# Causal masking of the row-max pass moved from the tensor engine to a fused add-and-max on the vector engine

A Trainium2 kernel in raw Bass, reviewed for correctness before it was run.

## The reference

~~~python
import numpy as np
import jax
import jax.numpy as jnp
def _softmax(x, axis=-1):
    return jax.nn.softmax(x, axis=axis)
def _gelu(x):
    return jax.nn.gelu(x, approximate=True)
def _silu(x):
    return jax.nn.silu(x)
def _sigmoid(x):
    return jax.nn.sigmoid(x)
def _layernorm(x, axis=-1, eps=1e-05):
    m = jnp.mean(x, axis=axis, keepdims=True)
    v = jnp.var(x, axis=axis, keepdims=True)
    return (x - m) / jnp.sqrt(v + eps)
def _scatter_add(tgt, idx, src, axis=0):
    return tgt.at[idx].add(src)
def _segment_sum(src, seg, n):
    return jax.ops.segment_sum(src, seg, n)
kernel_name = 'mk_seq_postln_d1_jaxref_r4_e8e808'
def setup_inputs(seed: int=0):
    np.random.seed(seed)
    _w = jnp.asarray
    def _L0_attn_setup():
        import jax, jax.numpy as jnp
        import numpy as np
        N_EMBD = 256
        N_HEAD = 16
        HEAD_SIZE = 64
        LN_EPS = 0.001
        key = jax.random.key(seed)
        ks = jax.random.split(key, 7)
        B, S, D, H, E = (4, 512, N_EMBD, N_HEAD, HEAD_SIZE)
        x = jax.random.normal(ks[0], (B, S, D), dtype=jnp.float32)
        scale = 1.0 / np.sqrt(D)
        Wq = jax.random.normal(ks[1], (H, D, E), dtype=jnp.float32) * scale
        Wk = jax.random.normal(ks[2], (H, D, E), dtype=jnp.float32) * scale
        Wv = jax.random.normal(ks[3], (H, D, E), dtype=jnp.float32) * scale
        Wo = jax.random.normal(ks[4], (H * E, D), dtype=jnp.float32) * scale
        gamma = jnp.ones((D,), dtype=jnp.float32)
        beta = jnp.zeros((D,), dtype=jnp.float32)
        return {'x': x, 'Wq': Wq, 'Wk': Wk, 'Wv': Wv, 'Wo': Wo, 'gamma': gamma, 'beta': beta}
    _L0_attn_in = _L0_attn_setup()
    def _L0_ffn_setup():
        import jax, jax.numpy as jnp
        import numpy as np
        DIM = 256
        HIDDEN = 768
        SCALE = 1.0 / 127.0
        def _dequant(w_int, dtype):
            return w_int.astype(dtype) * jnp.asarray(SCALE, dtype)
        key = jax.random.key(seed)
        k_x, k_g, k_u, k_d = jax.random.split(key, 4)
        x = jax.random.normal(k_x, (4, 512, DIM), dtype=jnp.float32)
        w_gate = jax.random.randint(k_g, (HIDDEN, DIM), -127, 128, dtype=jnp.int32)
        w_up = jax.random.randint(k_u, (HIDDEN, DIM), -127, 128, dtype=jnp.int32)
        w_down = jax.random.randint(k_d, (DIM, HIDDEN), -127, 128, dtype=jnp.int32)
        return {'x': x, 'w_gate': w_gate, 'w_up': w_up, 'w_down': w_down}
    _L0_ffn_in = _L0_ffn_setup()
    _d = {'L0_attn_x': _L0_attn_in['x'], 'L0_attn_Wq': _L0_attn_in['Wq'], 'L0_attn_Wk': _L0_attn_in['Wk'], 'L0_attn_Wv': _L0_attn_in['Wv'], 'L0_attn_Wo': _L0_attn_in['Wo'], 'L0_attn_gamma': _L0_attn_in['gamma'], 'L0_attn_beta': _L0_attn_in['beta'], 'L0_ffn_w_gate': _L0_ffn_in['w_gate'], 'L0_ffn_w_up': _L0_ffn_in['w_up'], 'L0_ffn_w_down': _L0_ffn_in['w_down']}
    _x0 = _d['L0_attn_x']
    _d['L0_attn_x'] = jax.random.normal(jax.random.fold_in(jax.random.key(seed), 1), (4, 1024, 256), dtype=_x0.dtype)
    del _x0
    return _d
def reference(L0_attn_x, L0_attn_Wq, L0_attn_Wk, L0_attn_Wv, L0_attn_Wo, L0_attn_gamma, L0_attn_beta, L0_ffn_w_gate, L0_ffn_w_up, L0_ffn_w_down):
    def _L0_attn_ref(x, Wq, Wk, Wv, Wo, gamma, beta):
        import jax, jax.numpy as jnp
        import numpy as np
        N_EMBD = 256
        N_HEAD = 16
        HEAD_SIZE = 64
        LN_EPS = 0.001
        B, S, D = x.shape
        H, _, E = Wq.shape
        q = jnp.einsum('bsd,hde->bhse', x, Wq)
        k = jnp.einsum('bsd,hde->bhse', x, Wk)
        v = jnp.einsum('bsd,hde->bhse', x, Wv)
        scores = jnp.einsum('bhse,bhte->bhst', q, k)
        causal = jnp.tril(jnp.ones((S, S), dtype=bool))
        scores = jnp.where(causal, scores / jnp.sqrt(jnp.float32(E)), jnp.float32(-jnp.inf))
        attn = jax.nn.softmax(scores, axis=-1)
        out = jnp.einsum('bhst,bhte->bhse', attn, v)
        heads = out.transpose(0, 2, 1, 3).reshape(B, S, H * E)
        y = x + heads @ Wo
        mu = jnp.mean(y, axis=-1, keepdims=True)
        var = jnp.mean(jnp.square(y - mu), axis=-1, keepdims=True)
        y = (y - mu) * jax.lax.rsqrt(var + LN_EPS) * gamma + beta
        return y
    def _L0_ffn_ref(x, w_gate, w_up, w_down):
        import jax, jax.numpy as jnp
        import numpy as np
        DIM = 256
        HIDDEN = 768
        SCALE = 1.0 / 127.0
        def _dequant(w_int, dtype):
            return w_int.astype(dtype) * jnp.asarray(SCALE, dtype)
        wg = _dequant(w_gate, x.dtype)
        wu = _dequant(w_up, x.dtype)
        wd = _dequant(w_down, x.dtype)
        gate = jnp.einsum('bsd,hd->bsh', x, wg)
        up = jnp.einsum('bsd,hd->bsh', x, wu)
        h = jax.nn.silu(gate) * up
        return jnp.einsum('bsh,dh->bsd', h, wd)
    x = L0_attn_x
    x = _layernorm(x + _L0_attn_ref(x, L0_attn_Wq, L0_attn_Wk, L0_attn_Wv, L0_attn_Wo, L0_attn_gamma, L0_attn_beta), axis=-1)
    x = _layernorm(x + _L0_ffn_ref(x, L0_ffn_w_gate, L0_ffn_w_up, L0_ffn_w_down), axis=-1)
    return x
_drawn_inputs = setup_inputs
def setup_inputs(seed=0):
    import zlib
    import numpy as np
    out = dict(_drawn_inputs(seed))
    spreads = {'L0_attn_gamma': (1.0, 0.2), 'L0_attn_beta': (0.0, 0.1)}
    factors = {}
    for name, (base, spread) in spreads.items():
        noise = np.random.default_rng([zlib.crc32(name.encode()), seed]).standard_normal(out[name].shape)
        drawn = base * np.exp(spread * noise) if base else spread * noise
        out[name] = jnp.asarray(drawn.astype(out[name].dtype))
    for name, factor in factors.items():
        out[name] = (out[name] * factor).astype(out[name].dtype)
    return out
~~~

## The kernel before

This version passed the check below.

Parts that the change does not touch are left out, as marked.

~~~python
import concourse.bass as bass
from concourse import mybir
from collections import namedtuple
from contextlib import ExitStack
F32 = mybir.dt.float32
F32R = mybir.dt.float32r
BF16 = mybir.dt.bfloat16
I32 = mybir.dt.int32
ALU = mybir.AluOpType
ACT = mybir.ActivationFunctionType
AX = mybir.AxisListType
P = 128
B, S, D = 4, 1024, 256
H, E = 16, 64
HID = 768
KD = D // P
QH = 4
NQ = H // QH
NIT = B * NQ
TT = S // P
CH = 512
NH6 = HID // P
LN_EPS_ATTN = 1e-3
LN_EPS = 1e-5
SCALE = float(E) ** -0.5
WSCALE = 1.0 / 127.0
MASKED = -1e30
STEPS = [(i, c) for c in range(S // CH) for i in range(4 * (c + 1))]
NS = len(STEPS)
NST = QH * NS
CHUNKS = [(j, c) for j in range(TT) for c in range(j // 4 + 1)]
NC = len(CHUNKS)
NMX = QH * (NC + 1)
LAG = 3
RING = 4
# ... lines 36 to 38 left out
RING_ORDER = ([("c", 0, k) for k in range(NC)] + [("t", 0, 0)] + [("c", 1, k) for k in range(NC)]
              + [("c", 2, 0), ("t", 1, 0)] + [("c", 2, k) for k in range(1, NC)]
              + [("c", 3, k) for k in range(3)] + [("t", 2, 0)] + [("c", 3, k) for k in range(3, NC)] + [("t", 3, 0)])
RING_AT = {e: n for n, e in enumerate(RING_ORDER)}
MAX_AT = {s: (2 + s // NS, s % NS) for s in range(2 * NS)}
MAX_NEXT_AT = {36 + k: k for k in range(NC)}
MAX1_BY_PROJ, MAX1_BY_V = [[0], [1], [2], [3]], [[4], [5, 6, 7], [8, 9], [10, 11]]
MAXT_AT = {1: 1, 14: 2, 26: 3}
WO_AT = [2, 3, 5, 6]
PROJ_AT = [27, 28, 30, 32]
STAGE_AT = [5, 11, 17, 20]
COPY_AT = {12 * n + 7: (n, 0) for n in range(QH)} | {12 * n + 15: (n, 1) for n in range(QH - 1)}
RECIP_AT = {12 * n + 20: n for n in range(QH - 1)}
NORM_AT = 40
def tail_at(ln1, ln1r, ln1n, aff, add, ln2r, x1, tr, rounds, ln3):
    return dict(LN1=ln1, LN1R=ln1r, LN1N=ln1n, AFF=aff, ADD=add, LN2R=ln2r, X1=x1, TR=tr, X1S=tr + 1,
                UP=rounds, GATE=[a + 1 for a in rounds], HS=[a + 2 for a in rounds], DOWN=[a + 5 for a in rounds],
                Y2=[a + 6 for a in rounds], LN3=ln3, LN3R=ln3 + 1, OUT=ln3 + 2)
STEADY = tail_at(0, 1, 2, 4, 5, 6, 8, 12, [14, 21, 35], 42)
LAST_A = tail_at(0, 1, 2, 4, 5, 6, 8, 12, [14, 21, 28], 35)
LAST_B = tail_at(1, 2, 3, 5, 7, 8, 10, 27, [28, 35, 42], 48)
TAIL_LAG = NQ + 1
XTRA = NIT - TAIL_LAG
LO_VECTOR = 3
Tail = namedtuple("Tail", "yt xt x1h x1l th hh hl st mv rs bk")
def build(nc, xT, x, wqkv, wo, wg, wu, wd, gamma, beta, out, yscr, rscr):
    ctx = ExitStack()
    with ctx:
        def sb(name, shape, dt=F32):
            return ctx.enter_context(nc.sbuf_tensor(name, shape, dt))
        def sem(name):
            return ctx.enter_context(nc.semaphore(name))
        raw = sb("raw", [P, S])
        xh, xl = sb("xh", [P, KD, S], F32R), sb("xl", [P, KD, S], F32R)
        WC = 3 * QH * E
        wh, wl = sb("wh", [P, KD, WC], F32R), sb("wl", [P, KD, WC], F32R)
        Q1, Q2 = sb("Q1", [P, QH, S], F32R), sb("Q2", [P, QH, S], F32R)
        K1, K2 = sb("K1", [P, QH, S], F32R), sb("K2", [P, QH, S], F32R)
        VW = 3 * E
        VH, VL = sb("VH", [P, TT, 2, VW], F32R), sb("VL", [P, TT, 2, VW], F32R)
        pe_ = sb("probs", [P, 2, CH])
        ph, pl = sb("probs_hi", [P, RING, CH], F32R), sb("probs_lo", [P, RING, CH], F32R)
        HT = sb("heads_T", [P, 2, S])
        rsum = sb("row_sums", [P, S])
        RB = sb("recip_bc", [P, S])
        S64, R64 = sb("sums64", [E, S // E]), sb("recip64", [E, S // E])
        mp = sb("max_part", [P, 2, NC])
        M8 = sb("neg_max8", [TT, 2, P], F32R)
        WoS = sb("wo_quad", [P, 2, D])
        y = sb("y", [P, TT, D])
        Wg, Wu, Wd = sb("w_gate", [P, KD, HID], F32R), sb("w_up", [P, KD, HID], F32R), sb("w_down", [P, NH6, D], F32R)
        y_tail, x_tail = sb("y_tail", [P, 2, D]), sb("x_tail", [P, 2, D])
        x1h, x1l = sb("x1T_hi", [P, KD, 2 * P], F32R), sb("x1T_lo", [P, KD, 2 * P], F32R)
        th, hh, hl = sb("tanh_h", [P, 2, 2 * P]), sb("h_hi", [P, 2, 2 * P], F32R), sb("h_lo", [P, 2, 2 * P], F32R)
        th_x = sb("tanh_extra", [P, 2, 2 * P])
        gm, bt = sb("gamma_bc", [P, D]), sb("beta_bc", [P, D])
        st, mv, rs = sb("bn_st", [P, NQ + 1, 2, 6]), sb("mean_var", [P, NQ + 1, 2, 2]), sb("rstd", [P, NQ + 1, 2])
        halves, eps_attn, eps_ln = sb("minus_half", [P, 2]), sb("eps_attn", [P, 2]), sb("eps_ln", [P, 2])
        carrier = sb("carrier", [1, 1])
        identf, identb = sb("ident_f", [P, P]), sb("ident_b", [P, P], BF16)
        maskS = sb("mask_keys_free", [P, P], BF16)
        maskT = sb("mask_queries_free", [P, 2 * P], BF16)
        mraw = th[:, :, :].rearrange("p a b -> p (a b)")
        bank = [ctx.enter_context(nc.psum_tensor(f"bank{i}", [P, CH], F32)) for i in range(8)]
        misc, mxb, stb, pvb = bank[0:2], bank[2:4], bank[4:6], bank[6:8]
        def tail_set(g, bufs, bk):
            return Tail(*bufs, st[:, g, :, :], mv[:, g, :, :], rs[:, g, :], bk)
        def carved(X, n):
            flat = X[:, :, :].rearrange("p a b -> p (a b)")
            return [flat[:, CH * k:CH * k + CH].rearrange("p (a b) -> p a b", a=2) for k in range(n)]
        def halved(X):
            return [X[:, CH * k:CH * k + CH].rearrange("p (a b) -> p a b", a=2) for k in range(2)]
        T = [tail_set(0, [y_tail, x_tail, x1h, x1l, th, hh, hl], misc)]
        xts = [*halved(rsum), y_tail]
        ths = [pe_[:, 0, :].rearrange("p (a b) -> p a b", a=2), pe_[:, 1, :].rearrange("p (a b) -> p a b", a=2), th_x]
        for g, (X, bk) in enumerate(((Q1, mxb), (Q2, stb), (K1, pvb))):
            c = carved(X, 4)
            T.append(tail_set(g + 1, [None, xts[g], c[0], c[1], ths[g], c[2], c[3]], bk))
        c = carved(xh, 4)
        T.append(tail_set(NQ, [*halved(raw), c[0], c[1], th_x, c[2], c[3]], mxb))
        EXTRA = NQ
        def rows_of(g, final):
            return y[:, 2 * g:2 * g + 2, :] if final else T[g].yt[:, :, :]
        raw_loaded = sem("raw_loaded")
        qk_dup = [sem("qk_dup0"), sem("qk_dup1")]
        max_row = [sem(f"max_row{n}") for n in range(QH)]
        sums_loaded, recip_stored, recip_bc = sem("sums_loaded"), sem("recip_stored"), sem("recip_bc_loaded")
        wo_loaded, y_stored, y_inited = sem("wo_loaded"), sem("y_stored"), sem("y_inited")
        tail_loaded = [sem(f"tail_loaded{g}") for g in range(NQ + 1)]
        out_stored = sem("out_stored")
        ffn_raw, consts_loaded = sem("ffn_raw_loaded"), sem("consts_loaded")
        const_step, const_b = sem("const_step"), sem("const_bf16")
        buf_init = sem("buffers_initialised")
        ffn_w = sem("ffn_weights_ready")
        raw_hi, raw_split = sem("raw_hi_done"), sem("raw_split_done")
        proj_mm, proj_hi, proj_lo = sem("proj_mm"), sem("proj_hi"), sem("proj_lo")
        v_mm, v_hi, v_lo = sem("v_mm"), sem("v_hi"), sem("v_lo")
        mx_mm, mx_read, mx_comb = sem("max_scores"), sem("max_read"), sem("max_combined")
        st_mm, exp_done, hi_done, pv_mm = sem("scores_mm"), sem("exp_done"), sem("probs_hi_done"), sem("pv_mm")
        lo_dve, lo_pool = sem("probs_lo_vector"), sem("probs_lo_pool")
        ht_copied, recip_done, ht_norm = sem("heads_copied"), sem("recip_done"), sem("heads_normed")
        wo_mm, y_added = sem("wo_mm"), sem("y_added")
        tdve, tpool = [sem(f"tail_dve{g}") for g in range(NQ + 1)], [sem(f"tail_pool{g}") for g in range(NQ + 1)]
        tact, tpe = [sem(f"tail_act{g}") for g in range(NQ + 1)], [sem(f"tail_pe{g}") for g in range(NQ + 1)]
        def started(v):
            assert isinstance(v, int) or v.min_val > 0, "a register's value has to be positive"
            return not isinstance(v, int) or v > 0
        DV = {k: n + 1 for n, k in enumerate(
            ["st1a", "st1b", "mv1a", "mv1b", "n1a", "n1b", "add", "st2a", "st2b", "mv2a", "mv2b", "x1a", "x1b", "x1lo"]
            + [f"{k}{r}" for r in range(3) for k in ("tg", "h", "hh", "y2")]
            + ["st3a", "st3b", "mv3a", "mv3b", "oa", "ob"])}
        PL = {k: n + 1 for n, k in enumerate(
            ["xb", "e1", "r1", "gam", "e2", "r2", "hl0", "hl1", "hl2", "e3", "r3"])}
        AC = {k: n + 1 for n, k in enumerate(["x1hi", "tanh0", "tanh1", "tanh2"])}
        PEC = {k: n + 1 for n, k in enumerate(["tr", "g0", "u0", "d0", "g1", "u1", "d1", "g2", "u2", "d2"])}
        ND, NP, NA, NPE = len(DV), len(PL), len(AC), len(PEC)
# ... lines 155 to 160 left out
        def finals(g):
            return XTRA if g == 0 else 0
        block = ctx.enter_context(nc.Block())
        @block.sync
        def _(sp):
            def bits(ap):
                return ap.bitcast(F32)
            def load_piece(nxt, p, seq_b, quad):
                if started(4 * nxt + p):
                    sp.wait_ge(raw_split, 4 * nxt + p)
                if not isinstance(nxt, int):
                    sp.wait_ge(raw_loaded, 1)
                if p < KD:
# ... lines 174 to 178 left out
            def dup(it, pair):
                a, b = 2 * pair, 2 * pair + 1
                sp.wait_ge(proj_hi, 16 * it + 8 * pair + 4)
                sp.dma_start(bits(Q1[E:P, a, :]), bits(Q1[0:E, a, :])).then_inc(qk_dup[pair], 16)
                sp.dma_start(bits(Q1[0:E, b, :]), bits(Q1[E:P, b, :])).then_inc(qk_dup[pair], 16)
                sp.wait_ge(proj_hi, 16 * it + 8 * pair + 8)
                sp.dma_start(bits(K2[0:E, a, :]), bits(K1[0:E, a, :])).then_inc(qk_dup[pair], 16)
                sp.dma_start(bits(K2[E:P, b, :]), bits(K1[E:P, b, :])).then_inc(qk_dup[pair], 16)
            def max_to_row(it, n):
                if isinstance(it, int) and it == 0:
                    sp.wait_ge(buf_init, 14)
                sp.wait_ge(mx_read, NMX * it + RING_AT["t", n, 0] + 1)
                row = E if n % 2 == 0 else 0
                sp.dma_start(bits(Q2[row:row + 1, n, :]).rearrange("o (j q) -> o j q", j=TT), bits(M8[:, n % 2, :]))\
# ... lines 193 to 218 left out
            def tail_load(tt, g=0):
# ... lines 220 to 226 left out
                x_load(tt, g)
            def tail_store(tt, n, g=0, final=False):
                sp.wait_ge(tdve[g], ND * n + DV["ob"])
                sp.wait_ge(raw_loaded, 1)
                dst = out.rearrange("b (j t p) d -> (b j) p t d", p=P, t=2)[bass.ds(tt, 1)]
                sp.dma_start(dst.rearrange("o p t d -> (o p) t d"), rows_of(g, final)).then_inc(out_stored, 16)
            def iteration(it, first=False, turn=None, tail=False, last=False):
                nxt = it + 1
                if tail:
# ... lines 236 to 301 left out
        def _(pe):
            mm, tr = nc.tensor.matmul, nc.tensor.transpose
            def proj(it, pair, u, first=False, y_at=0, tail=False):
                n = 8 * it + 4 * pair + u
                if pair == 0 and u == 0 and not first:
# ... lines 307 to 320 left out
                for k in range(KD):
                    for t, (a, b) in enumerate(terms):
                        last = mm(misc[u % 2][:, :], a[:, k, col:col + 2 * E], b[:, k, CH * c:CH * c + CH],
                                  start=(k == 0 and t == 0), stop=(k == KD - 1 and t == 2))
                last.then_inc(proj_mm, 1)
            def v_unit(it, u):
                if u < 2:
                    pe.wait_ge(proj_lo, 16 * it + 14 + 2 * u)
                else:
                    pe.wait_ge(v_lo, 8 * it + 2 * u - 2)
                col = 2 * QH * E
                for t in range(2):
                    tok = P * (2 * u + t)
                    n = 0
                    for k in range(KD):
                        for a, b in ((xh, wh), (xl, wh), (xh, wl)):
                            last = mm(misc[u % 2][:, 2 * P * t:2 * P * t + 2 * P], a[:, k, tok:tok + P],
                                      b[:, k, col:col + QH * E], start=(n == 0), stop=(n == 3 * KD - 1))
                            n += 1
                last.then_inc(v_mm, 1)
            def wo_unit(wi, u, alone=False):
                if u == 0:
                    pe.wait_ge(ht_norm, 2 * (wi + 1))
                    pe.wait_ge(wo_loaded, 16 * (wi + 1))
                if u < 2 and not alone:
                    pe.wait_ge(v_lo, 8 * wi + 14 + 2 * u)
                if u >= 2:
                    pe.wait_ge(y_added, 4 * wi + u - 1)
                for t in range(2):
                    tok = P * (2 * u + t)
                    for r in range(2):
                        last = mm(misc[u % 2][:, D * t:D * t + D], HT[:, r, tok:tok + P], WoS[:, r, :],
                                  start=(r == 0), stop=(r == 1))
                last.then_inc(wo_mm, 1)
            def max_chunk(it, n, k):
                e = RING_AT["c", n, k]
                if started(NMX * it + e - 1):
                    pe.wait_ge(mx_read, NMX * it + e - 1)
                j, c = CHUNKS[k]
                width = min(CH, P * (j + 1) - CH * c)
                diag = P * j - CH * c
                masked = diag < CH
                last = mm(mxb[e % 2][:, 0:width], Q1[:, n, P * j:P * j + P], K1[:, n, CH * c:CH * c + width],
                          start=True, stop=not masked)
                if masked:
                    last = mm(mxb[e % 2][:, diag:diag + P], identb[:, :], maskS[:, :], start=False, stop=True)
                last.then_inc(mx_mm, 1)
            def max_transpose(it, n):
                e = RING_AT["t", n, 0]
                pe.wait_ge(mx_read, NMX * it + e - 1)
                pe.wait_ge(mx_comb, QH * it + n + 1)
                tr(mxb[e % 2][0:TT, 0:P], mp[:, n % 2, 0:TT], identf[:, :]).then_inc(mx_mm, 1)
            def scores(it, s):
                n, (i, c) = s // NS, STEPS[s % NS]
                if started(NST * it + s - 1):
                    pe.wait_ge(hi_done, NST * it + s - 1)
                if s % NS == 0:
                    pe.wait_ge(max_row[n], 16 * (it + 1))
                o, lo = step_cols(i, c)
                q0 = CH * c
                mm(stb[s % 2][:, o:CH], K1[:, n, P * i:P * i + P], Q1[:, n, q0 + o:q0 + CH], start=True, stop=False)
                masked = P * i >= q0
                last = mm(stb[s % 2][:, o:CH], K2[:, n, P * i:P * i + P], Q2[:, n, q0 + o:q0 + CH],
                          start=False, stop=not masked)
                if masked:
                    last = mm(stb[s % 2][:, o:lo + P], identb[:, :], maskT[:, P - (lo - o):2 * P],
                              start=False, stop=True)
                last.then_inc(st_mm, 1)
            def pv(it, s):
# ... lines 390 to 394 left out
                o, _ = step_cols(i, c)
                v0 = 0 if n % 2 == 0 else E
                ops = [(VH, ph), (VH, pl), (VL, ph)]
                for t, (a, b) in enumerate(ops):
                    last = mm(pvb[c][:, o:CH], a[:, i, n // 2, v0:v0 + P], b[:, s % RING, o:CH],
                              start=(i == 0 and t == 0), stop=(i == 4 * c + 3 and t == 2))
                last.then_inc(pv_mm, 1)
            def t_transpose(n, g=0, it=None, final=False):
                pe.wait_ge(tdve[g], ND * n + DV["x1b"])
                if it is not None and g == 0:
                    pe.wait_ge(y_added, 4 * it)
                if g == EXTRA:
                    pe.wait_ge(mx_read, NMX * NIT)
                if final and g == 0:
                    pe.wait_ge(y_added, 4 * NIT)
                if final and g == 1:
# ... lines 411 to 455 left out
            def pair_ready(it, pair):
                pe.wait_ge(proj_lo, 16 * it + 8 * pair + 8)
                pe.wait_ge(qk_dup[pair], 64 * (it + 1))
            def iteration(it, first=False, tail=False, last=False):
                nxt = it + 1
                for u in range(4):
# ... lines 462 to 472 left out
                for s in range(NST):
# ... lines 474 to 476 left out
                    if s == LAG:
                        pe.wait_ge(v_lo, 8 * (it + 1))
                    if s in MAXT_AT and MAXT_AT[s] == 1:
                        max_transpose(it, 1)
                    if s in MAX_AT:
                        max_chunk(it, *MAX_AT[s])
                    if s in MAXT_AT and MAXT_AT[s] > 1:
                        max_transpose(it, MAXT_AT[s])
                    if s >= LAG:
                        pv(it, s - LAG)
                    if s in WO_AT and not first:
                        wo_unit(it - 1, WO_AT.index(s))
                    if not last:
                        if s in PROJ_AT:
                            proj(nxt, 0, PROJ_AT.index(s), y_at=4 * it, tail=tail)
                        if s in MAX_NEXT_AT:
                            if MAX_NEXT_AT[s] == 0:
                                pair_ready(nxt, 0)
                            max_chunk(nxt, 0, MAX_NEXT_AT[s])
                    if last:
                        tail_step(XTRA - 1, 0, s, LAST_A, NIT - 1)
                        tail_step(0, EXTRA, s, LAST_B, None)
                    elif tail:
                        tail_step(it - TAIL_LAG, 0, s, STEADY, it)
            for u in range(4):
                proj(0, 0, u, first=True)
            pe.wait_ge(const_b, 3)
            pe.wait_ge(buf_init, 14)
            pair_ready(0, 0)
            for k in range(NC):
                max_chunk(0, 0, k)
            iteration(0, first=True)
            with pe.Fori(1, TAIL_LAG) as it:
                iteration(it)
            with pe.Fori(TAIL_LAG, NIT - 1) as it:
                iteration(it, tail=True)
            iteration(NIT - 1, tail=True, last=True)
            for s in range(NST - LAG, NST):
                pv(NIT - 1, s)
            pe.wait_ge(tdve[0], ND * XTRA)
            for u in range(4):
                wo_unit(NIT - 1, u, alone=True)
            for g in range(NQ):
                t_transpose(finals(g), g, final=True)
            for r in range(3):
# ... lines 522 to 526 left out
        def _(act):
            A = nc.scalar.activation
            def stage(nxt, p):
# ... lines 530 to 533 left out
                if p < KD:
                    A(xh[:, p, :], raw[:, :], ACT.Copy).then_inc(raw_hi, 1)
                else:
                    A(wh[:, p - KD, :], raw[:, 0:WC], ACT.Copy).then_inc(raw_hi, 1)
            def proj_evac(it, pair, u):
# ... lines 539 to 545 left out
                for hd, rows in ((0, slice(0, E)), (1, slice(E, P))):
                    A(dst[rows, 2 * pair + hd, CH * c:CH * c + CH], misc[u % 2][rows, :], ACT.Copy, scale=sc).then_inc(proj_hi, 1)
            def v_evac(it, u):
                act.wait_ge(v_mm, 4 * it + u + 1)
# ... lines 550 to 556 left out
            def exp(it, s):
# ... lines 558 to 561 left out
                act.wait_ge(st_mm, NST * it + s + 1)
                A(pe_[:, s % 2, o:CH], stb[s % 2][:, o:CH], ACT.Exp).then_inc(exp_done, 1)
                if started(NST * it + s - RING + 1):
                    act.wait_ge(pv_mm, NST * it + s - RING + 1)
                A(ph[:, s % RING, o:CH], stb[s % 2][:, o:CH], ACT.Exp).then_inc(hi_done, 1)
            def copy_out(it, n, c):
                act.wait_ge(pv_mm, NST * it + NS * n + (4 if c == 0 else NS))
                if n < 2 and c == 0:
                    if started(4 * it):
# ... lines 571 to 587 left out
            def tail_step(n, g, s, at):
                if s == at["X1S"]:
                    t_x1(n, g)
                if s in at["GATE"]:
                    t_tanh(n, at["GATE"].index(s), g)
            def iteration(it, first=False, tail=False, last=False):
                nxt = it + 1
                for u in range(4):
# ... lines 596 to 631 left out
        def _(dve):
            V = nc.vector
            def proj_rest(it, pair, u):
                c, kind = u % 2, u // 2
                n = 16 * it + 8 * pair + 2 * u
                cols = slice(CH * c, CH * c + CH)
                for hd, rows in ((0, slice(0, E)), (1, slice(E, P))):
                    hx = 2 * pair + hd
                    dve.wait_ge(proj_hi, n + hd + 1)
                    if kind == 0:
                        V.scalar_tensor_tensor(Q2[rows, hx, cols], misc[u % 2][rows, :], SCALE,
                                               Q1[rows, hx, cols].bitcast(F32), ALU.mult, ALU.subtract).then_inc(proj_lo, 1)
                    else:
                        other = slice(E, P) if hd == 0 else slice(0, E)
                        V.tensor_tensor(K1[other, hx, cols], misc[u % 2][rows, :],
                                        K1[rows, hx, cols].bitcast(F32), ALU.subtract).then_inc(proj_lo, 1)
            def v_rest(it, u):
                dve.wait_ge(v_hi, 8 * it + 2 * u + 2)
                for t in range(2):
                    def part(X):
                        return X[:, 2 * u + t, :, :].rearrange("p r (a e) -> p r a e", e=E)[:, :, 0:3:2, :]
                    src = misc[u % 2][:, 2 * P * t:2 * P * t + 2 * P].rearrange("p (r a e) -> p r a e", r=2, a=2)
                    V.tensor_tensor(part(VL), src, part(VH).bitcast(F32), ALU.subtract).then_inc(v_lo, 1)
            def max_chunk(it, n, k):
                e = RING_AT["c", n, k]
                dve.wait_ge(mx_mm, NMX * it + e + 1)
                if k == 0:
                    if started(NMX * it + (RING_AT["t", n - 2, 0] + 1 if n >= 2 else 0)):
                        dve.wait_ge(mx_mm, NMX * it + (RING_AT["t", n - 2, 0] + 1 if n >= 2 else 0))
                j, c = CHUNKS[k]
                width = min(CH, P * (j + 1) - CH * c)
                at = j if c == 0 else TT + j - 4
                V.reduce_max(mp[:, n % 2, at:at + 1], mxb[e % 2][:, 0:width], AX.X).then_inc(mx_read, 1)
                if k == NC - 1:
                    dve.wait_ge(mx_read, NMX * it + e + 1)
                    V.tensor_tensor(mp[:, n % 2, 4:TT], mp[:, n % 2, 4:TT], mp[:, n % 2, TT:NC], ALU.max).then_inc(mx_comb, 1)
            def max_row8(it, n):
                e = RING_AT["t", n, 0]
                dve.wait_ge(mx_mm, NMX * it + e + 1)
                if n >= 2:
                    dve.wait_ge(max_row[n - 2], 16 * (it + 1))
                else:
                    if started(16 * it):
                        dve.wait_ge(max_row[n + 2], 16 * it)
                V.tensor_scalar(M8[:, n % 2, :], mxb[e % 2][0:TT, 0:P], -1.0, None, ALU.mult).then_inc(mx_read, 1)
            def probs_lo(it, s):
                i, c = STEPS[s % NS]
                o, _ = step_cols(i, c)
                dve.wait_ge(hi_done, NST * it + s + 1)
                V.tensor_tensor(pl[:, s % RING, o:CH], pe_[:, s % 2, o:CH], ph[:, s % RING, o:CH].bitcast(F32),
                                ALU.subtract).then_inc(lo_dve, 1)
            def recip(it, n):
                k = QH * it + n
                dve.wait_ge(sums_loaded, 16 * (k + 1))
                if started(16 * k):
                    dve.wait_ge(recip_stored, 16 * k)
                if started(2 * it + n // 2):
                    dve.wait_ge(ht_norm, 2 * it + n // 2)
                V.reciprocal(R64[:, :], S64[:, :]).then_inc(recip_done, 1)
            def y_add(wi, u, seq):
                dve.wait_ge(wo_mm, 4 * wi + u + 1)
                if u == 0:
                    dve.wait_ge(y_inited, 16 * (seq + 1))
                yy = y[:, 2 * u:2 * u + 2, :]
                V.tensor_tensor(yy, misc[u % 2][:, :].rearrange("p (t d) -> p t d", t=2), yy, ALU.add).then_inc(y_added, 1)
            def own(n, key, g):
                dve.wait_ge(tdve[g], ND * n + DV[key])
            def stats(n, x2, keys, g):
                for t in range(2):
# ... lines 701 to 703 left out
                for t in range(2):
                    V.bn_aggr(T[g].mv[:, t, :], T[g].st[:, t, :]).then_inc(tdve[g], 1)
            def normalise(n, key, g=0, final=False):
                dve.wait_ge(tpool[g], NP * n + PL[key])
                x2 = rows_of(g, final)
                for t in range(2):
                    V.tensor_scalar(x2[:, t, :], x2[:, t, :], T[g].mv[:, t, 0:1], T[g].rs[:, t:t + 1], ALU.subtract, ALU.mult).then_inc(tdve[g], 1)
            def t_ln1(n, g=0, final=False):
                if final:
                    dve.wait_ge(y_added, 4 * (NIT - 1) + g + 1)
                else:
                    dve.wait_ge(tail_loaded[g], 32 * (n + 1))
                stats(n, rows_of(g, final), ["st1a", "st1b"], g)
            def t_add(n, g=0, final=False):
                dve.wait_ge(tpool[g], NP * n + PL["gam"])
                V.tensor_tensor(rows_of(g, final), rows_of(g, final), T[g].xt[:, :, :], ALU.add).then_inc(tdve[g], 1)
                own(n, "add", g)
                stats(n, rows_of(g, final), ["st2a", "st2b"], g)
            def t_x1lo(n, g=0):
                dve.wait_ge(tact[g], NA * n + AC["x1hi"])
                V.tensor_tensor(T[g].x1l[:, :, :], T[g].bk[0][:, :].rearrange("p (k n) -> p k n", k=KD),
                                T[g].x1h[:, :, :].bitcast(F32), ALU.subtract).then_inc(tdve[g], 1)
            def t_glu(n, r, g=0):
                dve.wait_ge(tact[g], NA * n + AC[f"tanh{r}"])
                V.scalar_tensor_tensor(T[g].th[:, :, :], T[g].th[:, :, :], 1.0, T[g].bk[0][:, :].rearrange("p (k n) -> p k n", k=2),
                                       ALU.add, ALU.mult).then_inc(tdve[g], 1)
                own(n, f"tg{r}", g)
                V.tensor_tensor(T[g].th[:, :, :], T[g].bk[1][:, :].rearrange("p (k n) -> p k n", k=2), T[g].th[:, :, :], ALU.mult).then_inc(tdve[g], 1)
                own(n, f"h{r}", g)
                V.tensor_copy(T[g].hh[:, :, :], T[g].th[:, :, :]).then_inc(tdve[g], 1)
            def t_y2(n, r, g=0, final=False):
                dve.wait_ge(tpe[g], NPE * n + PEC[f"d{r}"])
                if r:
                    own(n, f"y2{r - 1}", g)
                V.scalar_tensor_tensor(rows_of(g, final), T[g].bk[0][:, :].rearrange("p (t d) -> p t d", t=2), 0.5 * WSCALE ** 3,
                                       rows_of(g, final), ALU.mult, ALU.add).then_inc(tdve[g], 1)
            def t_ln3(n, g=0, final=False):
                own(n, "y22", g)
                stats(n, rows_of(g, final), ["st3a", "st3b"], g)
# ... lines 743 to 745 left out
            def tail_step(n, g, s, at):
# ... lines 747 to 760 left out
                if s == at["OUT"]:
                    normalise(n, "r3", g)
            def iteration(it, first=False, tail=False, last=False):
                nxt = it + 1
                for u in range(4):
# ... lines 766 to 776 left out
                for s in range(NST):
# ... lines 778 to 784 left out
                    if s in MAX_AT:
                        max_chunk(it, *MAX_AT[s])
                    if s in MAXT_AT and MAXT_AT[s] > 1:
                        max_row8(it, MAXT_AT[s])
                    if s in MAX_NEXT_AT and not last:
                        max_chunk(nxt, 0, MAX_NEXT_AT[s])
                    if s % LO_VECTOR == LO_VECTOR - 1:
                        probs_lo(it, s)
                    if s in RECIP_AT:
                        recip(it, RECIP_AT[s])
                    if s - 1 in WO_AT and not first:
                        y_add(it - 1, WO_AT.index(s - 1), (it - 1) // NQ)
                    if not last:
                        if s - 1 in PROJ_AT:
                            proj_rest(nxt, 0, PROJ_AT.index(s - 1))
                    if last:
                        tail_step(XTRA - 1, 0, s, LAST_A)
                        tail_step(0, EXTRA, s, LAST_B)
                    elif tail:
                        tail_step(it - TAIL_LAG, 0, s, STEADY)
                if last:
                    for s in range(NST, LAST_B["OUT"] + 1):
                        tail_y2(0, EXTRA, s, LAST_B)
                        tail_step(0, EXTRA, s, LAST_B)
            V.memset(VH[:, :, :, E:2 * E].bitcast(F32), 1.0).then_inc(buf_init, 1)
            V.memset(VL[:, :, :, E:2 * E].bitcast(F32), 0.0).then_inc(buf_init, 1)
            for pair in range(2):
                a, b = 2 * pair, 2 * pair + 1
                for X in (Q2, K2):
                    V.memset(X[E:P, a, :].bitcast(F32), 0.0).then_inc(buf_init, 1)
                    V.memset(X[0:E, b, :].bitcast(F32), 0.0).then_inc(buf_init, 1)
            dve.wait_ge(buf_init, 10)
            for pair in range(2):
                V.memset(K2[E:E + 1, 2 * pair, :].bitcast(F32), 1.0).then_inc(buf_init, 1)
                V.memset(K2[0:1, 2 * pair + 1, :].bitcast(F32), 1.0).then_inc(buf_init, 1)
            dve.wait_ge(const_step, 8)
            V.tensor_copy(maskT[:, :], mraw[:, 0:2 * P]).then_inc(const_b, 1)
            V.tensor_copy(maskS[:, :], mraw[:, 2 * P:3 * P]).then_inc(const_b, 1)
            V.tensor_copy(identb[:, :], identf[:, :]).then_inc(const_b, 1)
            for u in range(4):
                proj_rest(0, 0, u)
            for k in range(NC):
                max_chunk(0, 0, k)
            iteration(0, first=True)
            with dve.Fori(1, TAIL_LAG) as it:
                iteration(it)
            with dve.Fori(TAIL_LAG, NIT - 1) as it:
                iteration(it, tail=True)
            iteration(NIT - 1, tail=True, last=True)
            recip(NIT - 1, QH - 1)
            for g in range(NQ):
                y_add(NIT - 1, g, B - 1)
                t_ln1(finals(g), g, final=True)
            for g in range(NQ):
                normalise(finals(g), "r1", g, final=True)
            for g in range(NQ):
                t_add(finals(g), g, final=True)
            for g in range(NQ):
# ... lines 843 to 855 left out
        def _(pool):
            G = nc.gpsimd
            def stage(nxt, p):
                pool.wait_ge(raw_hi, 4 * nxt + p + 1)
                if p < KD:
                    G.tensor_tensor(xl[:, p, :], raw[:, :], xh[:, p, :].bitcast(F32), ALU.subtract).then_inc(raw_split, 1)
                else:
                    G.tensor_tensor(wl[:, p - KD, :], raw[:, 0:WC], wh[:, p - KD, :].bitcast(F32), ALU.subtract).then_inc(raw_split, 1)
            def probs_lo(it, s):
# ... lines 865 to 874 left out
            def rstd(n, eps, dkey, ekey, g=0):
                pool.wait_ge(tdve[g], ND * n + DV[dkey])
                G.tensor_tensor(T[g].rs, T[g].mv[:, :, 1:2].rearrange("p t o -> p (t o)"), eps[:, :], ALU.add).then_inc(tpool[g], 1)
                own(n, ekey, g)
                G.tensor_tensor(T[g].rs, T[g].rs, halves[:, :], ALU.pow).then_inc(tpool[g], 1)
            def over_rows(v):
                return v[:, :].rearrange("p (o d) -> p o d", o=1).broadcast_to([P, 2, D])
            def t_xb(n, g=0, loads=None):
# ... lines 883 to 885 left out
                pool.wait_ge(consts_loaded, 32)
                G.tensor_tensor(T[g].xt[:, :, :], T[g].xt[:, :, :], over_rows(bt), ALU.add).then_inc(tpool[g], 1)
            def t_gamma(n, g=0, final=False):
                pool.wait_ge(tdve[g], ND * n + DV["n1b"])
                G.tensor_tensor(rows_of(g, final), rows_of(g, final), over_rows(gm), ALU.mult).then_inc(tpool[g], 1)
# ... lines 891 to 893 left out
            def tail_step(n, g, s, at):
# ... lines 895 to 904 left out
                if s == at["LN3R"]:
                    rstd(n, eps_ln, "mv3b", "e3", g)
            def iteration(it, first=False, tail=False, last=False):
                if not first:
                    norm(it - 1, 1)
# ... lines 910 to 924 left out
            G.memset(identf[:, :], 0.0).then_inc(const_step, 1)
            G.memset(mraw[:, :], 0.0).then_inc(const_step, 1)
            G.memset(halves[:, :], -0.5).then_inc(const_step, 1)
            G.memset(eps_attn[:, :], LN_EPS_ATTN).then_inc(const_step, 1)
# ... lines 929 to 962 left out
def kernel(L0_attn_x, L0_attn_Wq, L0_attn_Wk, L0_attn_Wv, L0_attn_Wo, L0_attn_gamma, L0_attn_beta,
# ... lines 964 to 983 left out
    aps = {k: nc.dram_tensor(k, a.shape, mybir.dt.from_np(a.dtype), kind="ExternalInput").ap() for k, a in arrays.items()}
    out = nc.dram_tensor("out", (B, S, D), F32, kind="ExternalOutput").ap()
    yscr = nc.dram_tensor("y_scratch", (S, D), F32, kind="Internal").ap()
    rscr = nc.dram_tensor("recip_scratch", (QH, S), F32, kind="Internal").ap()
# ... lines 988 to 992 left out
~~~

## The change

The row-max pass drops its identity-times-mask matmul, so each chunk of scores takes a single matmul. The vector engine adds the causal mask and takes the maximum in one `tensor_tensor_reduce`, using a mask widened to 512 columns with zeros before the triangular block. For rows whose keys span two chunks, the first chunk's maximum goes to `part` and becomes the starting value of the second reduction. This also removes the separate combine step and its semaphore.

~~~diff
--- before.py
+++ after.py
@@ -81,9 +81,10 @@
         HT = sb("heads_T", [P, 2, S])
         rsum = sb("row_sums", [P, S])
         RB = sb("recip_bc", [P, S])
         S64, R64 = sb("sums64", [E, S // E]), sb("recip64", [E, S // E])
-        mp = sb("max_part", [P, 2, NC])
+        mp, part = sb("row_max", [P, 2, TT]), sb("max_part", [P, 2, 4])
+        seen = sb("masked_scores", [P, CH], BF16)
         M8 = sb("neg_max8", [TT, 2, P], F32R)
         WoS = sb("wo_quad", [P, 2, D])
         y = sb("y", [P, TT, D])
         Wg, Wu, Wd = sb("w_gate", [P, KD, HID], F32R), sb("w_up", [P, KD, HID], F32R), sb("w_down", [P, NH6, D], F32R)
@@ -95,9 +96,9 @@
         st, mv, rs = sb("bn_st", [P, NQ + 1, 2, 6]), sb("mean_var", [P, NQ + 1, 2, 2]), sb("rstd", [P, NQ + 1, 2])
         halves, eps_attn, eps_ln = sb("minus_half", [P, 2]), sb("eps_attn", [P, 2]), sb("eps_ln", [P, 2])
         carrier = sb("carrier", [1, 1])
         identf, identb = sb("ident_f", [P, P]), sb("ident_b", [P, P], BF16)
-        maskS = sb("mask_keys_free", [P, P], BF16)
+        maskS = sb("mask_keys_free", [P, CH], BF16)
         maskT = sb("mask_queries_free", [P, 2 * P], BF16)
         mraw = th[:, :, :].rearrange("p a b -> p (a b)")
         bank = [ctx.enter_context(nc.psum_tensor(f"bank{i}", [P, CH], F32)) for i in range(8)]
         misc, mxb, stb, pvb = bank[0:2], bank[2:4], bank[4:6], bank[6:8]
@@ -132,9 +133,9 @@
         ffn_w = sem("ffn_weights_ready")
         raw_hi, raw_split = sem("raw_hi_done"), sem("raw_split_done")
         proj_mm, proj_hi, proj_lo = sem("proj_mm"), sem("proj_hi"), sem("proj_lo")
         v_mm, v_hi, v_lo = sem("v_mm"), sem("v_hi"), sem("v_lo")
-        mx_mm, mx_read, mx_comb = sem("max_scores"), sem("max_read"), sem("max_combined")
+        mx_mm, mx_read = sem("max_scores"), sem("max_read")
         st_mm, exp_done, hi_done, pv_mm = sem("scores_mm"), sem("exp_done"), sem("probs_hi_done"), sem("pv_mm")
         lo_dve, lo_pool = sem("probs_lo_vector"), sem("probs_lo_pool")
         ht_copied, recip_done, ht_norm = sem("heads_copied"), sem("recip_done"), sem("heads_normed")
         wo_mm, y_added = sem("wo_mm"), sem("y_added")
@@ -357,19 +358,13 @@
                 if started(NMX * it + e - 1):
                     pe.wait_ge(mx_read, NMX * it + e - 1)
                 j, c = CHUNKS[k]
                 width = min(CH, P * (j + 1) - CH * c)
-                diag = P * j - CH * c
-                masked = diag < CH
-                last = mm(mxb[e % 2][:, 0:width], Q1[:, n, P * j:P * j + P], K1[:, n, CH * c:CH * c + width],
-                          start=True, stop=not masked)
-                if masked:
-                    last = mm(mxb[e % 2][:, diag:diag + P], identb[:, :], maskS[:, :], start=False, stop=True)
-                last.then_inc(mx_mm, 1)
+                mm(mxb[e % 2][:, 0:width], Q1[:, n, P * j:P * j + P], K1[:, n, CH * c:CH * c + width],
+                   start=True, stop=True).then_inc(mx_mm, 1)
             def max_transpose(it, n):
                 e = RING_AT["t", n, 0]
-                pe.wait_ge(mx_read, NMX * it + e - 1)
-                pe.wait_ge(mx_comb, QH * it + n + 1)
+                pe.wait_ge(mx_read, NMX * it + e)
                 tr(mxb[e % 2][0:TT, 0:P], mp[:, n % 2, 0:TT], identf[:, :]).then_inc(mx_mm, 1)
             def scores(it, s):
                 n, (i, c) = s // NS, STEPS[s % NS]
                 if started(NST * it + s - 1):
@@ -499,9 +494,9 @@
                     elif tail:
                         tail_step(it - TAIL_LAG, 0, s, STEADY, it)
             for u in range(4):
                 proj(0, 0, u, first=True)
-            pe.wait_ge(const_b, 3)
+            pe.wait_ge(const_b, 4)
             pe.wait_ge(buf_init, 14)
             pair_ready(0, 0)
             for k in range(NC):
                 max_chunk(0, 0, k)
@@ -659,13 +654,16 @@
                     if started(NMX * it + (RING_AT["t", n - 2, 0] + 1 if n >= 2 else 0)):
                         dve.wait_ge(mx_mm, NMX * it + (RING_AT["t", n - 2, 0] + 1 if n >= 2 else 0))
                 j, c = CHUNKS[k]
                 width = min(CH, P * (j + 1) - CH * c)
-                at = j if c == 0 else TT + j - 4
-                V.reduce_max(mp[:, n % 2, at:at + 1], mxb[e % 2][:, 0:width], AX.X).then_inc(mx_read, 1)
-                if k == NC - 1:
-                    dve.wait_ge(mx_read, NMX * it + e + 1)
-                    V.tensor_tensor(mp[:, n % 2, 4:TT], mp[:, n % 2, 4:TT], mp[:, n % 2, TT:NC], ALU.max).then_inc(mx_comb, 1)
+                if j >= 4 and c == 0:
+                    V.reduce_max(part[:, n % 2, j - 4:j - 3], mxb[e % 2][:, 0:width], AX.X).then_inc(mx_read, 1)
+                else:
+                    if c == 1:
+                        dve.wait_ge(mx_read, NMX * it + RING_AT["c", n, CHUNKS.index((j, 0))] + 1)
+                    V.tensor_tensor_reduce(seen[:, 0:width], mxb[e % 2][:, 0:width], maskS[:, CH - width:CH], 1.0,
+                                           part[:, n % 2, j - 4:j - 3] if c == 1 else MASKED, ALU.add, ALU.max,
+                                           mp[:, n % 2, j:j + 1]).then_inc(mx_read, 1)
             def max_row8(it, n):
                 e = RING_AT["t", n, 0]
                 dve.wait_ge(mx_mm, NMX * it + e + 1)
                 if n >= 2:
@@ -818,10 +816,12 @@
                 V.memset(K2[E:E + 1, 2 * pair, :].bitcast(F32), 1.0).then_inc(buf_init, 1)
                 V.memset(K2[0:1, 2 * pair + 1, :].bitcast(F32), 1.0).then_inc(buf_init, 1)
             dve.wait_ge(const_step, 8)
             V.tensor_copy(maskT[:, :], mraw[:, 0:2 * P]).then_inc(const_b, 1)
-            V.tensor_copy(maskS[:, :], mraw[:, 2 * P:3 * P]).then_inc(const_b, 1)
+            V.tensor_copy(maskS[:, 3 * P:CH], mraw[:, 2 * P:3 * P]).then_inc(const_b, 1)
+            V.memset(maskS[:, 0:3 * P], 0.0).then_inc(const_b, 1)
             V.tensor_copy(identb[:, :], identf[:, :]).then_inc(const_b, 1)
+            dve.wait_ge(const_b, 4)
             for u in range(4):
                 proj_rest(0, 0, u)
             for k in range(NC):
                 max_chunk(0, 0, k)
~~~

## The check

The check is the build for the chip, then a run in the instruction-level simulator with its race detector on. The run must end, and the outputs must be finite and agree with the reference within bounds. The ways it can end:

A. it passes
B. a data race: two accesses to the same memory (SBUF, PSUM or DRAM) that nothing orders, a PSUM bank conflict among them
C. a semaphore race: a wait that different increments can meet, or an increment or clear that is not ordered with a wait and can change what the wait sees
D. deadlock or hang: instructions wait on each other for ever, whether the build finds the cycle, the simulator stops, or the run times out
E. NaN or inf turns up in an output or on the way
F. wrong values: finite, but they differ from the reference by more than the check allows
G. a read of memory that was never written or still holds another tile's data, or an access out of bounds
H. the build refuses the kernel: no space, an operand or instruction that the hardware rules do not allow, or a check of the builder such as low-precision accumulation
I. the chip stops the program with an error

## The review, before the run

**Mask geometry: safe.** The last chunk of row block j has width `P * (j + 1) - CH * c`, so its diagonal block is always the last 128 columns. `maskS[:, CH - width:CH]` ends in the triangle, and everything before it is zero. For j >= 4, c = 0 the chunk lies wholly below the diagonal, and plain `reduce_max` is right. The old product `identb` × `maskS` gave `maskS` itself, so the orientation is unchanged.

**Constants: safe.** `const_b` now gets four increments: `maskT`, two parts of `maskS`, `identb`. PE waits for 4. DVE, which now reads `maskS` itself, has its own `dve.wait_ge(const_b, 4)`. The two `maskS` writes are disjoint.

**`mx_read` counts: safe.** Each of the 12 chunks and one transpose per head still increments once, so `NMX` = 4·13 = 52 holds. The old combine incremented only `mx_comb`, which is gone.

**`part`: safe.**
- Chunk (j,1) waits for `RING_AT["c", n, CHUNKS.index((j, 0))] + 1`, which covers the same-engine read after write through the scalar pointer.
- Reuse by head n+2 comes many ring entries later. Each entry's `mx_mm` wait implies that `mx_read` had reached e-1.

**`mp`: safe.** All eight columns are written before the transpose. `max_transpose` waits for `NMX * it + e`, so every earlier entry has finished. Overwrites are held by the k == 0 wait on the transpose of head n-2, or on the whole previous iteration for n < 2.

**Deadlock from the tighter transpose wait: none found.**
- t1 at s=1 now needs (2,0), which both engines handle at s=0.
- t2 at s=14 needs (3,2). PE issues it just before the transpose, and DVE takes it before row8(2).
- t3 at s=26 needs (3,11), issued at s=23.
- The DVE work shown before these points depends only on PE work already issued.

**PSUM banks: safe.** Chunk e overwrites `mxb[e % 2]` after `mx_read >= e-1`, so entry e-2 has been read. Dropping the second matmul leaves a complete `start=True, stop=True` group. Only one input of the new op is in PSUM.

**SBUF space: fits.** My sum is about 210,020 bytes per partition before. The change adds 768 for `maskS` and 1,024 for `seen`, giving about 211,800 plus small padding. The Trainium skill's SBUF page leaves about 208 KiB, or 212,992.

**Numerics: safe.** `mp` is fp32, and `seen` in bf16 is never read. Scaled scores have a spread near 1, and the maximum is only a softmax shift, so even a slightly rounded maximum cancels.

**Least trusted place: `seen`.** It is one buffer written by every masked chunk.
- Entries k = 0, 1, 2, 3 write it back to back. Chunk e's wait on `mx_mm` proves only that e-2 is complete, so no semaphore orders e-1 against e. The same holds from head 1's last chunk to (2,0).
- Both writers are on VectorE, whose queue is strict FIFO, and nothing reads the data. The Trainium skill's VectorE page warns about a same-engine read after write, which is not the case here.
- Accumulating matmuls on PE already write one region repeatedly with no wait, and that passed.
- Against this, the set-up code does place `dve.wait_ge(buf_init, 10)` between overlapping memsets. A detector that demands a semaphore for every same-engine write pair would report `seen` at the first two chunks.

**Second doubt: the instruction form.** It combines an fp32 PSUM input, a bf16 SBUF input, a bf16 output, a pointer or immediate start value and an fp32 accumulator output. The operands all start at partition 0 and nothing shown forbids the mix, but the builder has not accepted this op before in the code shown.

Chances: A 53%, B 31%, C 1%, D 2%, E 1%, F 3%, G 1%, H 7%, I 1%.

Forecast: A

## The result

The version failed with a data race.

~~~text
RaceCondition: Single-core race (core 0)
WRITE(masked_scores) without proper synchronization with prior op WRITE(masked_scores) which is DVE instruction #27, but this WRITE is only synchronized with DVE instructions through #26.
Prior Instruction I-6928 : DVE TENSOR_TENSOR_REDUCE_ADD_MAX wait:S[max_scores]>=1 out=[dt.bfloat16@masked_scores_set:[[512, 128], [1, 128]], dt.float32@row_max_set:[[16, 128], [1, 1]]] in=[dt.float32@bank2_set:[[512, 128], [1, 128]], dt.bfloat16@mask_keys_free_set+384:[[512, 128], [1, 128]], -1000000000000000000000000000000, 1] isa_opcode=174 verify=True op_name=TENSOR_TENSOR_REDUCE_ADD_MAX rd1_en=True subdim=0 shape=CustomDveShape.TTSS imm2=0.0 row=1 perf_max=0 stateful=False 
Current Instruction I-6930 : DVE TENSOR_TENSOR_REDUCE_ADD_MAX wait:S[max_scores]>=2 out=[dt.bfloat16@masked_scores_set:[[512, 128], [1, 256]], dt.float32@row_max_set+1:[[16, 128], [1, 1]]] in=[dt.float32@bank3_set:[[512, 128], [1, 256]], dt.bfloat16@mask_keys_free_set+256:[[512, 128], [1, 256]], -1000000000000000000000000000000, 1] isa_opcode=174 verify=True op_name=TENSOR_TENSOR_REDUCE_ADD_MAX rd1_en=True subdim=0 shape=CustomDveShape.TTSS imm2=0.0 row=1 perf_max=0 stateful=False 
~~~

## The repair

A later version passed the same check. Against the failing version:

~~~diff
--- before.py
+++ after.py
@@ -77,19 +77,18 @@
         VW = 3 * E
         VH, VL = sb("VH", [P, TT, 2, VW], F32R), sb("VL", [P, TT, 2, VW], F32R)
         pe_ = sb("probs", [P, 2, CH])
         ph, pl = sb("probs_hi", [P, RING, CH], F32R), sb("probs_lo", [P, RING, CH], F32R)
         HT = sb("heads_T", [P, 2, S])
         rsum = sb("row_sums", [P, S])
         RB = sb("recip_bc", [P, S])
         S64, R64 = sb("sums64", [E, S // E]), sb("recip64", [E, S // E])
         mp, part = sb("row_max", [P, 2, TT]), sb("max_part", [P, 2, 4])
-        seen = sb("masked_scores", [P, CH], BF16)
         M8 = sb("neg_max8", [TT, 2, P], F32R)
         WoS = sb("wo_quad", [P, 2, D])
         y = sb("y", [P, TT, D])
         Wg, Wu, Wd = sb("w_gate", [P, KD, HID], F32R), sb("w_up", [P, KD, HID], F32R), sb("w_down", [P, NH6, D], F32R)
         y_tail, x_tail = sb("y_tail", [P, 2, D]), sb("x_tail", [P, 2, D])
         x1h, x1l = sb("x1T_hi", [P, KD, 2 * P], F32R), sb("x1T_lo", [P, KD, 2 * P], F32R)
         th, hh, hl = sb("tanh_h", [P, 2, 2 * P]), sb("h_hi", [P, 2, 2 * P], F32R), sb("h_lo", [P, 2, 2 * P], F32R)
         th_x = sb("tanh_extra", [P, 2, 2 * P])
         gm, bt = sb("gamma_bc", [P, D]), sb("beta_bc", [P, D])
@@ -128,19 +127,19 @@
         tail_loaded = [sem(f"tail_loaded{g}") for g in range(NQ + 1)]
         out_stored = sem("out_stored")
         ffn_raw, consts_loaded = sem("ffn_raw_loaded"), sem("consts_loaded")
         const_step, const_b = sem("const_step"), sem("const_bf16")
         buf_init = sem("buffers_initialised")
         ffn_w = sem("ffn_weights_ready")
         raw_hi, raw_split = sem("raw_hi_done"), sem("raw_split_done")
         proj_mm, proj_hi, proj_lo = sem("proj_mm"), sem("proj_hi"), sem("proj_lo")
         v_mm, v_hi, v_lo = sem("v_mm"), sem("v_hi"), sem("v_lo")
-        mx_mm, mx_read = sem("max_scores"), sem("max_read")
+        mx_mm, mx_read, mx_due = sem("max_scores"), sem("max_read"), sem("max_scores_due")
         st_mm, exp_done, hi_done, pv_mm = sem("scores_mm"), sem("exp_done"), sem("probs_hi_done"), sem("pv_mm")
         lo_dve, lo_pool = sem("probs_lo_vector"), sem("probs_lo_pool")
         ht_copied, recip_done, ht_norm = sem("heads_copied"), sem("recip_done"), sem("heads_normed")
         wo_mm, y_added = sem("wo_mm"), sem("y_added")
         tdve, tpool = [sem(f"tail_dve{g}") for g in range(NQ + 1)], [sem(f"tail_pool{g}") for g in range(NQ + 1)]
         tact, tpe = [sem(f"tail_act{g}") for g in range(NQ + 1)], [sem(f"tail_pe{g}") for g in range(NQ + 1)]
         def started(v):
             assert isinstance(v, int) or v.min_val > 0, "a register's value has to be positive"
             return not isinstance(v, int) or v > 0
@@ -654,19 +653,20 @@
                     if started(NMX * it + (RING_AT["t", n - 2, 0] + 1 if n >= 2 else 0)):
                         dve.wait_ge(mx_mm, NMX * it + (RING_AT["t", n - 2, 0] + 1 if n >= 2 else 0))
                 j, c = CHUNKS[k]
                 width = min(CH, P * (j + 1) - CH * c)
                 if j >= 4 and c == 0:
                     V.reduce_max(part[:, n % 2, j - 4:j - 3], mxb[e % 2][:, 0:width], AX.X).then_inc(mx_read, 1)
                 else:
                     if c == 1:
                         dve.wait_ge(mx_read, NMX * it + RING_AT["c", n, CHUNKS.index((j, 0))] + 1)
-                    V.tensor_tensor_reduce(seen[:, 0:width], mxb[e % 2][:, 0:width], maskS[:, CH - width:CH], 1.0,
+                    dve.sem_inc(mx_due, 1)
+                    V.tensor_tensor_reduce(mxb[e % 2][:, 0:width], mxb[e % 2][:, 0:width], maskS[:, CH - width:CH], 1.0,
                                            part[:, n % 2, j - 4:j - 3] if c == 1 else MASKED, ALU.add, ALU.max,
                                            mp[:, n % 2, j:j + 1]).then_inc(mx_read, 1)
             def max_row8(it, n):
                 e = RING_AT["t", n, 0]
                 dve.wait_ge(mx_mm, NMX * it + e + 1)
                 if n >= 2:
                     dve.wait_ge(max_row[n - 2], 16 * (it + 1))
                 else:
                     if started(16 * it):
~~~

## Which parts matter

Each of these was run through the same check:

- only the part of the repair at lines 137 to 137 (from `mx_mm, mx_read = sem("max_scores"), sem("max_read")`) of the failing version: failed with a data race, as before
- the repair without its part at lines 86 to 86 (from `seen = sb("masked_scores", [P, CH], BF16)`) of the failing version: passed the check

## Why

The fault is the new scratch tile `seen`. It is one buffer, and every masked chunk writes it from column 0: `V.tensor_tensor_reduce(seen[:, 0:width], ...)`. Nothing reads it; only the fp32 result in `mp` is wanted. The full-width output still counts as a write to memory.

The message is about the first two chunks of head 0. `CHUNKS` begins with (0, 0) and (1, 0), and `RING_ORDER` puts them at ring entries 0 and 1.
- Entry 0 has width 128. It waits for `max_scores` >= 1, reads bank2 and the mask from column 384, and writes `masked_scores` columns 0 to 127 and `row_max` column 0.
- Entry 1 has width 256. It waits for `max_scores` >= 2, reads bank3 and the mask from column 256, and writes `masked_scores` columns 0 to 255 and `row_max` column 1.

These are the operands printed in the error. The two writes overlap in 128 columns.

The wait that every chunk has before entry e on VectorE is `dve.wait_ge(mx_mm, NMX * it + e + 1)`, and entries 0 and 1 of the first iteration have no other. The matmul that raises this count first waited for `mx_read` >= e-1, which proves entries up to e-2 finished. Entry e-1 is not covered. For e = 1 of the first iteration the tensor engine does not wait for `mx_read` at all, because `started(0)` is false. The detector does not take VectorE program order as an order between the two writes, so it reports the second as synchronised only through the instruction before the first.

By the same count, other neighbouring masked entries are unordered, such as head 0's chunks 1 and 2 in the first iteration. Head 1's last chunk and head 2's first are too, unless a line left out between them orders them. A (j, 1) chunk is ordered, because it waits for the `mx_read` of chunk (j, 0), which comes after every earlier entry. The run stopped at the first pair.

The repair's effective hunk sends the full-width output back into `mxb[e % 2]`, the bank it was read from. Neighbouring entries now write different banks. Two entries apart, the order is complete: entry e raises `mx_read`, the matmul of e+2 waits for it through `pe.wait_ge(mx_read, NMX * it + e - 1)`, and VectorE waits for that matmul. By the code this removes the reported race, since the overlapping pair no longer exists.

The runs of parts show two things. Declaring `mx_due` alone fails as before. Leaving the unused `seen` allocation in place still passes, so deleting it only frees space.

The runs do not separate the new output from `dve.sem_inc(mx_due, 1)`, which sits in the same hunk. No line shown waits on `mx_due`. The Trainium skill's PSUM page says that a semaphore operation run by the sequencer waits only for earlier instructions to be dispatched, so by itself it does not prove an earlier write complete. Why it was added is not settled.

Two other repairs follow from the same counts, both not run. One gives `seen` two slots chosen by `e % 2`, if SBUF has room for the extra 1,024 bytes per partition; by the review's sum it may not. The other puts a wait for `mx_read` >= `NMX * it + e` before each fused reduction when that value is positive.

## On a chip

Probably only the checker objects: `seen` is new in this change and no line reads it, so whatever order its bytes land in cannot reach the output. This rests on the code; the skill pages measure stale same-engine reads after writes on VectorE, but say nothing of two unordered writes to dead memory.

## The review in hindsight

The review found the exact buffer, the exact count ("no semaphore orders e-1 against e") and the exact place ("would report `seen` at the first two chunks"), then forecast A and left B at 31%.

The step that misled is the use made of "Accumulating matmuls on PE already write one region repeatedly with no wait, and that passed." The sentence is true of the earlier version, but it carried a precedent from accumulating TensorE writes over to plain overwrites on VectorE, without checking that the detector treats them alike. "Both writers are on VectorE, whose queue is strict FIFO, and nothing reads the data" is also true, but it was counted towards a pass although queue order and dead data did not satisfy the check.

The closer precedent was on the same engine and was quoted in the review: `dve.wait_ge(buf_init, 10)` stands between the zero memsets of `K2` and the memsets of ones over some of the same rows. That is a write after a write, guarded by a semaphore. It should have outweighed the TensorE comparison.

The remaining checks, such as mask geometry, `mx_read` counts and the tighter transpose wait, are consistent with the repaired version, which keeps those lines and passes.

## What to carry to other kernels

When an instruction is swapped for a fused one that also writes a full-width output, treat that output as a buffer with writers to order, even if nothing ever reads it. In this hand-synchronised kernel the detector reported two overlapping VectorE writes with no wait that proved the first complete; being on one engine in program order was not enough. Work out which entry each wait really proves finished: with a two-bank ring it was e-2, so a single shared scratch raced, while an output that alternated with the ring's banks passed.
